# A change to a kernel

A Trainium2 kernel in raw Bass. Each change is traced through the code before it is run; then its result is given, and at the end why.

## The inputs

From the reference program:

~~~python
kernel_name = 'mk_seq_preln_d1_jaxref_r8_6cd500'
~~~

The reference program's inputs, by name, type and shape:

~~~text
L0_attn_x: float32 [4, 512, 256]
L0_attn_Wq: float32 [256, 256]
L0_attn_Wk: float32 [256, 256]
L0_attn_Wv: float32 [256, 256]
L0_attn_Wo: float32 [256, 256]
L0_attn_lq1: float32 [8]
L0_attn_lk1: float32 [8]
L0_attn_lq2: float32 [8]
L0_attn_lk2: float32 [8]
L0_ffn_router_weight: float32 [16, 256]
L0_ffn_e_bias: float32 [16]
L0_ffn_w_up: float32 [16, 256, 128]
L0_ffn_w_down: float32 [16, 128, 256]
L0_ffn_shared_up: float32 [256, 512]
L0_ffn_shared_down: float32 [512, 256]
~~~

## The kernel

This version passes the check below. Parts that the changes do not touch are left out, as marked.

~~~python
import math
from contextlib import ExitStack
from collections import namedtuple
import concourse.bass as bass
from concourse import mybir
F32 = mybir.dt.float32
F32R = mybir.dt.float32r
BF16 = mybir.dt.bfloat16
ALU = mybir.AluOpType
ACT = mybir.ActivationFunctionType
AX = mybir.AxisListType
P = 128
LAMBDA_INIT = 0.8 - 0.6 * math.exp(-0.3 * 12)
EPS = 1e-5
GROUPS = 4
MASKED = -2.0e38
FAR = -1.0e30
# ... lines 18 to 33 left out
def chained(eng, semaphore, base=0):
    count = [0]
    def link(ins):
        count[0] += 1
        ins.then_inc(semaphore, 1)
        eng.wait_ge(semaphore, base + count[0])
    link.count = count
    return link
# ... lines 42 to 47 left out
def entries(buf, first, n):
    return buf[:, bass.ds(first, n), :]
def entry(buf, at):
    return entries(buf, at, 1).rearrange("p a s -> p (a s)")
def load_kq(sp, D, K, S, i, j):
    rows = 3 * D.HD
    sp.dma_start(K.k_ring[0:3 * D.ROWS, j, :].bitcast(F32),
                 S.k[bass.ds(i, 1)].rearrange("g s c r t -> (g s c r) t").bitcast(F32)
                 ).then_inc(K.kq_loaded[j], 16)
    for s in range(D.SH):
        sp.dma_start(K.q_ring[s * rows:(s + 1) * rows, j, s, :].bitcast(F32),
                     S.q[bass.ds(i, 1), s].rearrange("g c r t -> (g c r) t").bitcast(F32)
                     ).then_inc(K.kq_loaded[j], 16)
def load_v(sp, K, S, i, j):
    sp.dma_start(K.v_ring[:, j].rearrange("p t h w -> p (t h w)"),
                 S.v[bass.ds(i, 1)].rearrange("g p w -> (g p) w")).then_inc(K.v_loaded[j], 16)
STEP_LOADS = 1 + 4
def project(nc, D, K, S):
    B, T, E, TB, KC, G, HD, VD, VW = D.B, D.T, D.E, D.TB, D.KC, D.G, D.HD, D.VD, D.VW
    made = {}
    with ExitStack() as st:
# ... lines 69 to 91 left out
        sems("passed x_loaded lam_loaded eps_set ident_set ones_set rings_set w_high w_low dve_step var_ready "
             "std_ready xn_ready xT_turned xTh_ready xTl_ready qk_done v_done ph_ready pl_ready "
             "v_copied parts_stored lam_dot lam_exped")
        M = named(made)
        LN_STEPS = 2 * TB
        STORED = (6 * KC + 1) * 16
        block = st.enter_context(nc.Block())
        @block.sync
        def _(sp):
            def load_x(b, slot):
                sp.dma_start(M.x[:, slot], S.x[bass.ds(b, 1)].rearrange("o (t p) e -> p (o t) e", p=P)
                             ).then_inc(M.x_loaded, 16)
            def store_parts(b, first=False):
                sp.wait_ge(M.ph_ready, 4 * b + 4)
                sp.wait_ge(M.pl_ready, 4 * b + 4 + 4)
                for m in range(KC):
                    steps = bass.ds(b * G + m * (G // KC), G // KC)
                    for dst, part, copies in ((S.q, m, (0, 0, 1)), (S.k, KC + m, (0, 1, 0))):
                        for c, low in enumerate(copies):
                            src = (M.part_l if low else M.part_h)[:, part, :]
                            sp.dma_start(dst[steps, :, c].rearrange("g s r t -> (g s) r t").bitcast(F32),
                                         src.bitcast(F32)).then_inc(M.parts_stored, 16)
                sp.wait_ge(M.v_copied, TB * b + TB + 4)
                sp.dma_start(S.v[bass.ds(b * G, G)].rearrange("g p w -> p g w"),
                             M.v[:, :].rearrange("p g t h w -> p g (t h w)")).then_inc(M.parts_stored, 16)
# ... lines 117 to 138 stand in the diff
            for n, w in enumerate((S.wq, S.wk, S.wv, S.wo)):
                act.dma_start(M.w_raw[:, n], w.rearrange("(c p) n -> p c n", p=P)).then_inc(w_loaded[n], 16)
            for n, v in enumerate((S.lq1, S.lk1, S.lq2, S.lk2)):
                act.dma_start(M.lam_in[:, n, :], v.partition_broadcast(P)).then_inc(M.lam_loaded, 16)
            act.wait_ge(M.eps_set, 1)
            def high(n):
                act.wait_ge(w_loaded[n], 16)
                act.copy(M.w_h[:, n] if n < 3 else K.wo_h[:, :, :], M.w_raw[:, n]).then_inc(M.w_high, 1)
            def spread(b):
# ... lines 148 to 155 left out
            def parts_high(b):
                act.wait_ge(M.parts_stored, STORED * b + 16)
# ... lines 158 to 172 left out
            with act.Fori(0, B - 1) as b:
# ... lines 174 to 176 left out
            turned_high(B - 1)
            parts_high(B - 1)
# ... lines 179 to 181 left out
        def _(pool):
            pool.sem_inc(M.parts_stored, 16)
# ... lines 184 to 203 left out
            pool.memset(K.k_ring[:, :, :].bitcast(F32), 1.0).then_inc(M.rings_set, 1)
            pool.memset(K.q_ring[:, :, :, :].bitcast(F32), 0.0).then_inc(M.rings_set, 1)
            low(3)
        @block.vector
        def _(dve):
            def x_tile(b, t):
                return M.x[:, bass.ds(b % 2, 1), t, :].rearrange("p o e -> p (o e)")
            def norm(b):
                dve.wait_ge(M.x_loaded, 16 * b + 16)
                stand(dve, M.passed)
                for t in range(TB):
                    dve.bn_stats(M.stats[:, t, :], x_tile(b, t)).then_inc(M.dve_step, 1)
                dve.wait_ge(M.dve_step, LN_STEPS * b + TB)
                stand(dve, M.passed)
                for t in range(TB):
                    dve.bn_aggr(M.mv[:, t, :], M.stats[:, t, :]).then_inc(
                        M.var_ready if t == TB - 1 else M.dve_step, 1)
                dve.wait_ge(M.std_ready, b + 1)
                dve.reciprocal(M.rstd[:, :], M.std[:, :]).then_inc(M.dve_step, 1)
                dve.wait_ge(M.dve_step, LN_STEPS * b + 2 * TB)
                dve.wait_ge(M.xT_turned, b + 1)
                for t in range(TB):
                    dve.tensor_scalar(M.xn[:, t, :], x_tile(b, t), M.mv[:, t, 0:1],
                                      M.rstd[:, t:t + 1], ALU.subtract, ALU.mult).then_inc(M.xn_ready, 1)
# ... lines 228 to 232 left out
            def parts_low(b):
                for c in range(4):
                    dve.wait_ge(M.ph_ready, 4 * b + c + 1)
                    dve.scalar_tensor_tensor(M.part_l[:, c, :], M.ps_qk[c][:, :],
                                             D.SCALE if c < KC else 1.0,
                                             M.part_h[:, c, :].bitcast(F32), ALU.mult,
                                             ALU.subtract).then_inc(M.pl_ready, 1)
            norm(0)
            with dve.Fori(0, B - 1) as b:
# ... lines 242 to 244 left out
            turned_low(B - 1)
            parts_low(B - 1)
            link = chained(dve, M.dve_step, LN_STEPS * B)
            dve.wait_ge(M.lam_loaded, 64)
            pairs = M.lam_in[:, :, :].rearrange("p (a two) d -> p a two d", two=2)
            link(dve.tensor_tensor(M.lam_pr[:, :, :], pairs[:, :, 0, :], pairs[:, :, 1, :], ALU.mult))
            dve.tensor_reduce(M.lam_sum[:, :], M.lam_pr[:, :, :], AX.X, ALU.add).then_inc(M.lam_dot, 1)
            dve.wait_ge(M.lam_exped, 1)
            link(dve.tensor_tensor(K.neg_lam[:, :], M.lam_exp[:, 1:2], M.lam_exp[:, 0:1], ALU.subtract))
            link(dve.tensor_scalar(K.neg_lam[:, :], K.neg_lam[:, :], -LAMBDA_INIT, None, ALU.add))
        @block.tensor
        def _(pe):
            pe.wait_ge(M.ident_set, 2)
            with pe.Fori(0, B) as b:
                pe.wait_ge(M.xn_ready, TB * b + TB)
# ... lines 260 to 267 left out
                for part in range(4):
                    n, m = part // KC, part % KC
                    if m == 0:
                        pe.wait_ge(M.w_low, n + 1)
                    for c in range(KC):
                        ins = matmul3(pe, M.ps_qk[part][:, :],
# ... lines 274 to 286 left out
def attend(nc, D, K, S):
    T, TB, VD, VW, SH, ROWS, HD, STEPS = D.T, D.TB, D.VD, D.VW, D.SH, D.ROWS, D.HD, D.STEPS
    RING, E, KC, NS, NX = D.RING, D.E, D.KC, D.NS, D.NX
    ROUNDS = STEPS // RING
    made = {}
    with ExitStack() as st:
# ... lines 293 to 299 left out
        tensor("first", [P, TB, 2, VD])
        tensor("second", [P, TB, 2, VD])
# ... lines 302 to 312 left out
        sems("passed masks_set pv_zeroed s_filled exp_done max_filled max_read max_step max_halves m_turned "
             "m_copied weights_high weights_low cut_done pv_stage pv_copied out_turned acc_stored recip_step recip_ready parts_ready mixed")
        M = named(made)
# ... lines 316 to 321 left out
        CHUNKS = 5
        WEIGHT_ROUNDS = NX // RING
        FILLS = [(3, [s]) for s in range(SH)] + [(2, [s]) for s in range(SH)] + [(1, [0, 1]), (1, [2, 3])] \
            + [(0, list(range(SH)))]
        NF = len(FILLS)
        block = st.enter_context(nc.Block())
        @block.sync
        def _(sp):
# ... lines 330 to 336 stand in the diff
                    sources = (S.w_up[e].rearrange("o a i -> (o a) i"), S.w_down[e].rearrange("o i e -> (o i) e"))
                sp.dma_start(up.rearrange("p (c i) -> p c i", c=KC), sources[0].rearrange("(c p) i -> p c i", p=P)
                             ).then_inc(weights_loaded[j % 2], 16)
                sp.dma_start(down, sources[1]).then_inc(weights_loaded[j % 2], 16)
            def load_max(i, j):
                sp.wait_ge(M.m_copied, i + 1)
                for s in range(SH):
                    sp.dma_start(K.q_ring[3 * ROWS:3 * ROWS + 2, j, s, :].bitcast(F32),
                                 M.m_rows[s::SH, j, :].bitcast(F32)).then_inc(m_loaded[j], 16)
            load_max(0, 0)
            def step(i, j, last=False, weights=True):
                if not (last and j > 0):
                    sp.wait_ge(M.pv_stage, 3 * i + 3)
                    load_v(sp, K, S, i + RING - 1, (j - 1) % RING)
                if not (last and j == RING - 1):
# ... lines 352 to 354 left out
                if not last:
                    sp.wait_ge(M.s_filled, CHUNKS * i + CHUNKS)
                    load_kq(sp, D, K, S, i + RING, j)
# ... lines 358 to 365 left out
            for j in range(RING):
                step(STEPS - RING + j, j, last=True, weights=False)
        @block.gpsimd
        def _(pool):
# ... lines 370 to 379 left out
                               channel_multiplier=1).then_inc(M.masks_set, 1)
            def split_low(n, j):
                at = entry(K.ffn_h, n), entry(K.ffn_l, n)
                pool.wait_ge(M.weights_high, n + 1)
                pool.tensor_tensor(at[1], M.weights[:, j % 2, :], at[0].bitcast(F32), ALU.subtract
                                   ).then_inc(M.weights_low, 1)
            def cut(view):
                pool.affine_select(out=view, in_=view, pattern=[[0, SH], [1, P]], compare_op=ALU.is_ge,
# ... lines 388 to 393 stand in the diff
                                       M.recip[:, j % 2, :, :, n].unsqueeze(3).to_broadcast([P, TB, 2, VD]),
                                       ALU.mult).then_inc(M.parts_ready, 1)
                pool.wait_ge(M.parts_ready, 2 * i + 2)
                pool.tensor_tensor(entry(K.attn, i), M.first[:, :, :, :].rearrange("p t h d -> p (t h d)"),
# ... lines 398 to 405 stand in the diff
                pool.wait_ge(M.exp_done, CHUNKS * i + 4 + 2)
                stand(pool, M.passed)
                tiles = M.probs[:, 2:4].rearrange("p u n q -> p (u n) q")
                cut(tiles[:, :, 0:P])
                cut(tiles[:, :, T - P:T])
                pool.wait_ge(M.exp_done, CHUNKS * i + 5 + 2)
# ... lines 412 to 417 stand in the diff
                step(j, j, first=j == 0)
            with pool.Fori(1, WEIGHT_ROUNDS) as r:
                for j in range(RING):
                    step(r * RING + j, j)
            with pool.Fori(WEIGHT_ROUNDS, ROUNDS) as r:
                for j in range(RING):
                    step(r * RING + j, j, weights=False)
            mix(STEPS - 1, RING - 1)
        @block.scalar
        def _(act):
# ... lines 428 to 432 left out
                act.wait_ge(M.s_filled, CHUNKS * i + u + 1)
                act.wait_ge(M.pv_stage, 3 * i + u // 2 + 1)
                act.activation(M.probs[:, u], M.ps_s[:, parity], ACT.Exp).then_inc(M.exp_done, 1)
            def copy_max(i, j):
                act.wait_ge(M.m_turned, i + 1)
                act.copy(M.m_rows[:, j, :], M.ps_turn[0][0:2 * SH, :]).then_inc(M.m_copied, 1)
            def copy_pv(i):
                act.wait_ge(M.pv_stage, 3 * i + 3 + 3)
# ... lines 441 to 447 stand in the diff
                exp(i, 0, (CHUNKS * j) % 2)
                exp(i, 1, (CHUNKS * j + 1) % 2)
                if not (last and j == RING - 1):
                    copy_max(i + 1, (j + 1) % RING)
                if not first:
                    copy_pv(i - 1)
                for u in range(2, CHUNKS):
                    exp(i, u, (CHUNKS * j + u) % 2)
                if weights:
                    split_high(i, j)
            r_turns = [0]
            copy_max(0, 0)
            for j in range(RING):
                step(j, j, first=j == 0)
            with act.Fori(1, WEIGHT_ROUNDS) as r:
                r_turns[0] = r
# ... lines 464 to 468 left out
            for j in range(RING):
                step(STEPS - RING + j, j, last=True, weights=False)
            copy_pv(STEPS - 1)
        @block.vector
        def _(dve):
            dve.sem_inc(M.max_read, 2)
            dve.sem_inc(M.acc_stored, 2)
            dve.sem_inc(M.mixed, 2)
            def reduce(i, j, f, first=False):
                tile, heads = FILLS[f]
                if f == 0 and not first:
# ... lines 480 to 485 left out
            def halves(i, first=False):
                dve.wait_ge(M.max_read, NF * i + NF + 2)
                if not first:
# ... lines 489 to 494 left out
            def store(i, j):
                dve.wait_ge(M.out_turned, i + 2)
                dve.wait_ge(M.mixed, i + 1)
# ... lines 498 to 502 left out
                r = M.recip[:, j % 2]
                dve.reciprocal(r.rearrange("p t h two -> p t (h two)"), M.sums_pv[:, j % 2, :, :, VD]
                               ).then_inc(M.recip_step, 1)
                dve.wait_ge(M.recip_step, i + 1)
                odd = r.rearrange("p t h two -> p (t h) two")[:, :, 1]
                dve.tensor_scalar(odd, odd, K.neg_lam[:, 0:1], None, ALU.mult).then_inc(M.recip_ready, 1)
            def step(i, j, first=False, last=False):
                ahead = not (last and j >= RING - 2)
# ... lines 511 to 517 stand in the diff
            for i in range(2):
                for f in range(NF):
                    reduce(i, i, f, first=i == 0)
                halves(i, first=i == 0)
            for j in range(RING):
                step(j, j, first=j == 0)
            with dve.Fori(1, ROUNDS - 1) as r:
                for j in range(RING):
                    step(r * RING + j, j)
            for j in range(RING):
                step(STEPS - RING + j, j, last=True)
            store(STEPS - 1, RING - 1)
        @block.tensor
        def _(pe):
# ... lines 532 to 535 left out
            def scores(i, j, u):
                parity = (CHUNKS * j + u) % 2
                if u == 0:
                    pe.wait_ge(m_loaded[j], 16 * SH * (rounds[0] + 1))
                pe.wait_ge(M.exp_done, CHUNKS * i + u + 1)
                for n, s, kb, col in chunk(u):
                    q0 = kb * P
                    ins = pe.matmul(M.ps_s[:, parity, n, col:col + T - q0],
                                    K.k_ring[:, j, q0:q0 + P], K.q_ring[:, j, s, q0:T],
                                    start=True, stop=True)
                ins.then_inc(M.s_filled, 1)
# ... lines 547 to 585 left out
            def step(i, j, first=False, last=False):
                ahead = not (last and j >= RING - 2)
# ... lines 588 to 591 left out
                        for f in fills:
                            maxima(i + 2, (j + 2) % RING, f)
                scores(i, j, 0)
                more(0)
                scores(i, j, 1)
                if not first:
                    pv(i - 1, (j - 1) % RING, 2)
                if not (last and j == RING - 1):
                    pe.wait_ge(M.m_copied, i + 1)
# ... lines 601 to 612 stand in the diff
                scores(i, j, 4)
                pv(i, j, 0)
                more(7, 8)
                pv(i, j, 1)
                more(9, 10)
            for i in range(2):
                pe.wait_ge(K.kq_loaded[i], 16 * STEP_LOADS)
                for f in range(NF):
                    maxima(i, i, f)
                if i == 0:
                    turn_max(0)
            for j in range(RING):
                step(j, j, first=j == 0)
# ... lines 626 to 630 left out
            for j in range(RING):
                step(STEPS - RING + j, j, last=True)
            pv(STEPS - 1, RING - 1, 2)
            pe.wait_ge(M.acc_stored, STEPS - 1 + 2)
            turn_out(STEPS - 1)
def experts(nc, D, K, S):
    B, T, E, TB, KC, G, VD, NE, NX, NS = D.B, D.T, D.E, D.TB, D.KC, D.G, D.VD, D.NE, D.NX, D.NS
    H = G * 2 * TB
    GS = NE // GROUPS
    made = {}
    with ExitStack() as st:
        tensor, banks, sems = allocator(nc, st, made, "experts_")
        tensor("x_sb", [P, B * TB, E])
        tensor("square", [P, H, VD])
# ... lines 645 to 656 left out
        tensor("rw_raw", [NE, E])
        tensor("rw_h", [P, KC, P], F32R)
        tensor("rw_l", [P, KC, P], F32R)
        tensor("logitsT", [NE, T])
        tensor("combT", [NE, T])
        tensor("score", [P, TB, NE])
        tensor("biased", [P, TB, NE])
        tensor("bias", [P, NE])
        tensor("pair_sums", [P, TB * GROUPS, 6])
        tensor("group_score", [P, TB, GROUPS])
        tensor("group_mask", [P, TB, GROUPS])
        tensor("top_val", [P, TB])
        tensor("top_key", [P, TB, NE])
        tensor("first_hot", [P, TB, NE])
        tensor("second_hot", [P, TB, NE])
        tensor("order", [P, NE])
        tensor("comb", [P, TB, NE])
# ... lines 674 to 685 left out
        sems("passed x_loaded router_loaded order_set rw_turned rw_high rw_low rw_zeroed "
             "squared mean_ready head_std_ready dve_step heads_normed heads_turned aTh_ready aTl_ready "
# ... lines 688 to 690 left out
        M = named(made)
        def half(b):
            return (b % 2) * T
        def later(what, b, n, last):
            if n < NX:
                what(b, n)
            elif not last:
# ... lines 698 to 700 left out
        def _(sp):
            sp.dma_start(M.rw_raw[:, :], S.router_w).then_inc(M.router_loaded, 16)
            sp.dma_start(M.bias[:, :], S.e_bias.partition_broadcast(P)).then_inc(M.router_loaded, 16)
            for b in range(B):
                if b:
                    sp.wait_ge(M.x_loaded, 16 * b)
                sp.dma_start(M.x_sb[:, b * TB:(b + 1) * TB, :], S.x[b].rearrange("(t p) e -> p t e", p=P)
                             ).then_inc(M.x_loaded, 16)
            def store_comb(b):
                sp.wait_ge(M.comb_copied, b + 2)
                sp.dma_start(S.comb[:, bass.ds(b * T, T)], M.combT[:, :]).then_inc(M.comb_stored, 16)
                sp.wait_ge(M.comb_stored, 16 * b + 32)
                stand(sp, M.passed)
            def load_weight(b, e):
                sp.wait_ge(M.weighted, NE * b + e + 1)
                sp.dma_start(M.weight[:, e % 4, :],
                             S.comb[e:e + 1, bass.ds(b * T, T)].rearrange("o t -> (o t)").partition_broadcast(P)
                             ).then_inc(weight_loaded[e % 4], 16)
            def store_out(b, pair):
                sp.wait_ge(M.y_ready, 2 * b + pair + 1 + 4)
                sp.dma_start(S.out.rearrange("b (t p) e -> p (b t) e", p=P)[:, bass.ds(b * TB + 2 * pair, 2), :],
                             M.y[:, pair]).then_inc(M.y_stored, 16)
            store_comb(0)
            def batch(b, first=False, last=False):
                for e in range(NE):
                    load_weight(b, e)
                    if e == 4 and not first:
                        store_out(b - 1, 0)
                        store_out(b - 1, 1)
                if not last:
                    store_comb(b + 1)
            batch(0, first=True)
            with sp.Fori(1, B - 1) as b:
                batch(b)
            batch(B - 1, last=True)
            store_out(B - 1, 0)
            store_out(B - 1, 1)
            sp.wait_ge(M.y_stored, 16 * 2 * B + 16)
        @block.gpsimd
        def _(pool):
# ... lines 741 to 749 left out
            def square(b):
                heads = entries(K.attn, b * G, G).rearrange("p g (x d) -> p (g x) d", d=VD)
                pool.tensor_tensor(M.square[:, :, :], heads, heads, ALU.mult).then_inc(M.squared, 1)
            def weigh(b, n):
# ... lines 754 to 756 left out
                pool.wait_ge(weight_loaded[e % 4], 16 * ((NE // 4) * b + e // 4 + 1))
                pool.wait_ge(M.low_done, k + 1)
                pool.tensor_tensor(M.act[:, n % 2, :], M.relu[:, n % 2, :], M.weight[:, e % 4, :],
                                   ALU.mult).then_inc(M.weighted, 1)
            square(0)
            pool.memset(M.rw_h[:, :, :].bitcast(F32), 0.0).then_inc(M.rw_zeroed, 1)
            pool.memset(M.rw_l[:, :, :].bitcast(F32), 0.0).then_inc(M.rw_zeroed, 1)
            for e in range(NE):
# ... lines 765 to 774 stand in the diff
        @block.scalar
        def _(act):
            act.sem_inc(M.low_done, 2)
            act.sem_inc(M.down_done, 2)
            act.sem_inc(M.act_done, 2)
            act.sem_inc(M.out_turned, 2)
            def head_spread(b):
                act.wait_ge(M.mean_ready, b + 1)
# ... lines 783 to 796 left out
            def copy_logits(b):
                act.wait_ge(M.logits_done, b + 1)
                act.copy(M.logitsT[:, :], M.ps_x[0][0:NE, :]).then_inc(M.logits_copied, 1)
            def score(b):
                act.wait_ge(M.logits_turned, b + 1)
                act.activation(M.score[:, :, :].rearrange("p t e -> p (t e)"),
                               M.ps_x[1][:, 0:TB * NE], ACT.Sigmoid).then_inc(M.scored, 1)
            def copy_comb(b):
                act.wait_ge(M.comb_turned, b + 2)
                act.wait_ge(M.comb_stored, 16 * b + 16)
                act.copy(M.combT[:, :], M.ps_x[0][0:NE, :]).then_inc(M.comb_copied, 1)
# ... lines 808 to 824 left out
            act.copy(M.rw_h[:, :, 0:NE], M.ps_x[0][:, 0:KC * NE].rearrange("p (c e) -> p c e", c=KC)
# ... lines 826 to 830 left out
            copy_logits(0)
            score(0)
            copy_comb(0)
            relu(0, 0)
            relu(0, 1)
            high(0, 0)
            def batch(b, last=False):
                for n in range(NX):
# ... lines 839 to 857 stand in the diff
                batch(b)
            batch(B - 1, last=True)
        @block.vector
        def _(dve):
            ROUTER_STEPS = 35
            STEPS = 4 + 2 * TB + ROUTER_STEPS
            def mean_square(b):
                dve.wait_ge(M.squared, b + 1)
                dve.tensor_reduce(M.mean_sq[:, :], M.square[:, :, :], AX.X, ALU.add).then_inc(M.mean_ready, 1)
            def norm_heads(b):
                link = chained(dve, M.dve_step, STEPS * b)
                dve.wait_ge(M.head_std_ready, b + 1)
                link(dve.reciprocal(M.head_rstd[:, :], M.head_std[:, :]))
                link(dve.tensor_scalar(M.head_rstd[:, :], M.head_rstd[:, :], 1.0 - LAMBDA_INIT, None, ALU.mult))
                dve.wait_ge(M.rows_turned, b + 1)
                heads = entries(K.attn, b * G, G).rearrange("p g (t h d) -> p g t h d", t=TB, d=VD)
                scale = M.head_rstd[:, :].rearrange("p (g t h) -> p g t h", t=TB, h=2)
                for t in range(TB):
                    dve.tensor_tensor(M.normed[:, t, :].rearrange("p (g h d) -> p g h d", g=G, d=VD),
                                      heads[:, :, t], scale[:, :, t].unsqueeze(3).to_broadcast([P, G, 2, VD]),
                                      ALU.mult).then_inc(M.heads_normed, 1)
            def heads_low(b):
                for c in range(KC):
                    dve.wait_ge(M.aTh_ready, KC * b + c + 1)
                    dve.tensor_tensor(M.aT_l[:, c, :], M.ps_t[c][:, :], M.aT_h[:, c, :].bitcast(F32),
                                      ALU.subtract).then_inc(M.aTl_ready, 1)
            def add_rows(b):
                base = STEPS * b + 2
                dve.wait_ge(M.x_loaded, 16 * b + 16)
                dve.wait_ge(M.projected, b + 1)
                for pair in range(2):
                    rows = entries(M.x_sb, b * TB + 2 * pair, 2).rearrange("p t e -> p (t e)")
                    dve.tensor_tensor(rows, rows, M.ps_x[pair][:, :], ALU.add).then_inc(M.dve_step, 1)
                dve.wait_ge(M.dve_step, base + 2)
                stand(dve, M.passed)
                for t in range(TB):
                    dve.bn_stats(M.stats[:, t, :], entry(M.x_sb, b * TB + t)).then_inc(M.dve_step, 1)
                dve.wait_ge(M.dve_step, base + 2 + TB)
                stand(dve, M.passed)
                for t in range(TB):
                    dve.bn_aggr(M.mv[:, t, :], M.stats[:, t, :]).then_inc(
                        M.var_ready if t == TB - 1 else M.dve_step, 1)
            def norm_rows(b):
                dve.wait_ge(M.std_ready, b + 1)
                dve.reciprocal(M.rstd[:, :], M.std[:, :]).then_inc(M.dve_step, 1)
                dve.wait_ge(M.dve_step, STEPS * b + 4 + 2 * TB)
                dve.wait_ge(M.heads_turned, b + 1)
                for t in range(TB):
                    dve.tensor_scalar(M.normed[:, t, :], entry(M.x_sb, b * TB + t), M.mv[:, t, 0:1],
                                      M.rstd[:, t:t + 1], ALU.subtract, ALU.mult).then_inc(M.rows_normed, 1)
# ... lines 908 to 911 left out
                    dve.tensor_tensor(M.xT_l[:, c, at], M.ps_t[c][:, :], M.xT_h[:, c, at].bitcast(F32),
                                      ALU.subtract).then_inc(M.xTl_ready, 1)
            def over(x, n):
                return x[:, :].unsqueeze(2).to_broadcast([P, TB, n])
            def top(link, vals, n, hot):
                key = M.top_key[:, :, 0:n]
                link(dve.tensor_reduce(M.top_val[:, :], vals, AX.X, ALU.max))
                link(dve.tensor_tensor(key, vals, over(M.top_val, n), ALU.is_equal))
# ... lines 920 to 935 stand in the diff
                                           M.bias[:, :].unsqueeze(1).to_broadcast([P, TB, NE]), ALU.add))
                    s = M.biased[:, :, :].rearrange("p t (g k) -> p (t g) k", g=GROUPS)
                    for at, d in ((0, 1), (3, 2), (5, 3)):
                        link(dve.tensor_tensor(M.pair_sums[:, :, at:at + GS - d], s[:, :, 0:GS - d],
# ... lines 940 to 962 stand in the diff
            def activate(b, n):
                k = NX * b + n
                if n < NS:
                    dve.wait_ge(M.relu_done, k + 1 + 2)
                    dve.wait_ge(M.low_done, k + 1)
                    left = M.relu[:, n % 2, :]
                else:
                    dve.wait_ge(M.weighted, NE * b + n - NS + 1 + 4)
                    left = M.act[:, n % 2, :]
                dve.tensor_tensor(M.act[:, n % 2, :], left, M.relu[:, n % 2, :], ALU.mult
# ... lines 973 to 979 left out
            def add_out(b, pair):
# ... lines 981 to 983 left out
                dve.tensor_tensor(M.y[:, pair].rearrange("p t e -> p (t e)"),
                                  rows.rearrange("p t e -> p (t e)"), M.ps_t[pair][:, :], ALU.add
                                  ).then_inc(M.y_ready, 1)
            dve.sem_inc(M.high_done, 2)
            dve.wait_ge(M.rw_high, 1)
            dve.tensor_tensor(M.rw_l[:, :, 0:NE], M.ps_x[0][:, 0:KC * NE].rearrange("p (c e) -> p c e", c=KC),
                              M.rw_h[:, :, 0:NE].bitcast(F32), ALU.subtract).then_inc(M.rw_low, 1)
            mean_square(0)
            norm_heads(0)
            heads_low(0)
            add_rows(0)
            norm_rows(0)
# ... lines 996 to 1002 stand in the diff
            low(0, 0)
            def batch(b, first=False, last=False):
                for n in range(NX):
                    later(low, b, n + 1, last)
                    later(activate, b, n + 2, last)
                    if n == 1 and not first:
# ... lines 1009 to 1028 stand in the diff
            batch(B - 1, last=True)
            add_out(B - 1, 0)
            add_out(B - 1, 1)
        @block.tensor
        def _(pe):
            def turn_heads(b):
                pe.wait_ge(M.heads_normed, TB * b + TB)
                pe.wait_ge(M.y_ready, 2 * b + 2)
                turn(M.heads_turned)
            def turn_rows(b):
                pe.wait_ge(M.rows_normed, TB * b + TB)
                turn(M.rows_turned)
            def turn(semaphore):
# ... lines 1042 to 1046 left out
            def project_heads(b):
                pe.wait_ge(M.aTl_ready, KC * b + KC)
                pe.wait_ge(M.comb_copied, b + 1)
                for t in range(TB):
                    for c in range(KC):
                        ins = matmul3(pe, M.ps_x[t // 2][:, (t % 2) * E:(t % 2 + 1) * E],
                                      [x[:, c, t * P:(t + 1) * P] for x in (M.aT_h, M.aT_l)],
                                      [w[:, c, :] for w in (K.wo_h, K.wo_l)],
                                      start=c == 0, stop=c == KC - 1)
                ins.then_inc(M.projected, 1)
# ... lines 1057 to 1064 left out
            def turn_logits(b):
                pe.wait_ge(M.logits_copied, b + 1)
                stand(pe, M.passed)
                for t in range(TB):
                    ins = pe.transpose(M.ps_x[1][:, t * NE:(t + 1) * NE],
                                       M.logitsT[:, t * P:(t + 1) * P], K.ident[0:NE, 0:NE])
                ins.then_inc(M.logits_turned, 1)
            def turn_comb(b):
                pe.wait_ge(M.comb_ready, b + 1)
                for t in range(TB):
                    ins = pe.transpose(M.ps_x[0][0:NE, t * P:(t + 1) * P], M.comb[:, t, :], K.ident[:, :])
# ... lines 1076 to 1102 left out
            for c in range(KC):
                ins = pe.transpose(M.ps_x[0][:, c * NE:(c + 1) * NE], M.rw_raw[:, c * P:(c + 1) * P],
                                   K.ident[0:NE, 0:NE])
            ins.then_inc(M.rw_turned, 1)
            turn_heads(0)
            pe.wait_ge(M.rw_low, 1)
            project_heads(0)
            turn_rows(0)
            logits(0)
            turn_logits(0)
            up(0, 0)
            up(0, 1)
            turn_comb(0)
            def batch(b, first=False, last=False):
                for n in range(NX):
                    later(up, b, n + 2, last)
# ... lines 1119 to 1135 stand in the diff
            with pe.Fori(1, B - 1) as b:
                batch(b)
            batch(B - 1, last=True)
            turn_out(B - 1, 0)
            turn_out(B - 1, 1)
def layer_kernel(nc, x, wq, wk, wv, wo, lq1, lk1, lq2, lk2, router_w, e_bias, w_up, w_down,
                 shared_up, shared_down, out):
    D, S = Shapes(), Tensors()
    kept = {}
    D.B, D.T, D.E = x.shape
    D.HD = lq1.shape[0]
    D.VD = 2 * D.HD
    D.VW = D.VD + 1
    D.KC = D.E // P
    D.TB = D.T // P
    D.SH = 4
    D.ROWS = D.SH * D.HD
    D.G = D.E // D.ROWS
    D.STEPS = D.B * D.G
    D.NE = router_w.shape[0]
    D.NS = shared_up.shape[1] // P
    D.NX = D.NS + D.NE
    D.SCALE = D.HD ** -0.5
    assert D.KC == 2 and D.TB == 4 and D.ROWS == 32 and w_up.shape[2] == P and D.STEPS % 4 == 0 and D.NS == 4 and D.B == 4
    S.x, S.wq, S.wk, S.wv, S.wo, S.lq1, S.lk1, S.lq2, S.lk2 = x, wq, wk, wv, wo, lq1, lk1, lq2, lk2
    S.router_w, S.e_bias, S.w_up, S.w_down = router_w, e_bias, w_up, w_down
    S.shared_up, S.shared_down, S.out = shared_up, shared_down, out
    D.RING = 4
    S.q = nc.dram_tensor("q_halves", [D.STEPS, D.SH, 3, D.HD, D.T], F32R, kind="Internal").ap()
    S.k = nc.dram_tensor("k_halves", [D.STEPS, D.SH, 3, D.HD, D.T], F32R, kind="Internal").ap()
    S.v = nc.dram_tensor("values", [D.STEPS, P, D.TB * 2 * D.VW], F32, kind="Internal").ap()
    S.comb = nc.dram_tensor("comb_rows", [D.NE, D.B * D.T], F32, kind="Internal").ap()
    with ExitStack() as ctx:
        tensor, _, _ = allocator(nc, ctx, kept)
        tensor("attn", [P, D.STEPS, D.TB * 2 * D.VD])
# ... lines 1171 to 1177 left out
        with ExitStack() as attention:
# ... lines 1179 to 1184 left out
            K = named(kept)
            project(nc, D, K, S)
            attend(nc, D, K, S)
        experts(nc, D, K, S)
# ... lines 1189 to 1207 left out
~~~

## The check

Each version is built for the chip and then run in the instruction-level simulator with its race detector on. The run must end, and the outputs must be finite and agree with the reference within bounds. A version can fail by a data race, a semaphore race, a deadlock, NaN or inf, wrong values, a read of memory that it has not written, or a refusal by the build. The simulator fills memory that was never written with NaN and refuses most reads of bytes that still belong to an earlier tile.

## Change 1, to the kernel above

~~~diff
--- before.py
+++ after.py
@@ -117,22 +117,18 @@
             load_x(0, 0)
             sp.wait_ge(M.x_loaded, 16)
             load_x(1, 1)
-            store_parts(0)
-            sp.wait_ge(M.parts_stored, STORED + 16)
-            sp.wait_ge(M.rings_set, 2)
-            for j in range(D.RING):
-                load_kq(sp, D, K, S, j, j)
-                if j < D.RING - 1:
-                    load_v(sp, K, S, j, j)
-            sp.wait_ge(M.x_loaded, 32)
-            sp.wait_ge(M.xn_ready, TB)
-            load_x(2, 0)
-            store_parts(1)
-            sp.wait_ge(M.x_loaded, 48)
-            sp.wait_ge(M.xn_ready, 2 * TB)
-            load_x(3, 1)
-            store_parts(2)
-            store_parts(3)
+            for b in range(B):
+                if b < B - 2:
+                    sp.wait_ge(M.x_loaded, 16 * (b + 2))
+                    sp.wait_ge(M.xn_ready, TB * (b + 1))
+                    load_x(b + 2, b % 2)
+                store_parts(b)
+                if b == 2:
+                    sp.wait_ge(M.rings_set, 2)
+                    for j in range(D.RING):
+                        load_kq(sp, D, K, S, j, j)
+                        if j < D.RING - 1:
+                            load_v(sp, K, S, j, j)
             sp.wait_ge(M.parts_stored, STORED * B + 16)
         @block.scalar
         def _(act):
@@ -330,7 +326,7 @@
             def load_weights(n, j):
                 sp.wait_ge(M.weights_low, n + 1)
                 up, down = M.weights[:, j % 2, 0:E], M.weights[:, j % 2, E:2 * E]
-                if j is n:
+                if isinstance(n, int):
                     sources = S.shared_up[:, n * P:(n + 1) * P], S.shared_down[n * P:(n + 1) * P, :]
                 else:
                     e = bass.ds(n - NS, 1)
@@ -388,6 +384,7 @@
                                    fill=0.0, base=0, channel_multiplier=-1).then_inc(M.cut_done, 1)
             def mix(i, j):
                 pool.wait_ge(M.recip_ready, i + 1)
+                pool.wait_ge(M.mixed, i + 2)
                 pv = M.sums_pv[:, j % 2].rearrange("p t (h two) w -> p t h two w", two=2)
                 for n, o in enumerate((M.first, M.second)):
                     pool.tensor_tensor(o[:, :, :, :], pv[:, :, :, n, 0:VD],
@@ -398,8 +395,6 @@
                                    M.second[:, :, :, :].rearrange("p t h d -> p (t h d)"), ALU.add
                                    ).then_inc(M.mixed, 1)
             def step(i, j, first=False, weights=True):
-                if not first:
-                    mix(i - 1, (j - 1) % RING)
                 pool.wait_ge(M.exp_done, CHUNKS * i + 2 + 2)
                 stand(pool, M.passed)
                 cut(M.probs[:, 0:2].rearrange("p u n q -> p (u n) q")[:, :, 0:P])
@@ -412,6 +407,8 @@
                 stand(pool, M.passed)
                 halves = M.probs[:, 4].rearrange("p n (a q) -> p (n a) q", a=2)
                 cut(halves[:, :, 0:P])
+                if not first:
+                    mix(i - 1, (j - 1) % RING)
                 if weights:
                     split_low(i, j)
             for j in range(RING):
@@ -441,7 +438,7 @@
                 act.wait_ge(M.out_turned, i + 1)
                 act.copy(M.pv_copy[:, :], M.ps_pv[0][:, :]).then_inc(M.pv_copied, 1)
             def split_high(n, j):
-                turn = n // 2 if j is n else r_turns[0] * (RING // 2) + j // 2
+                turn = n // 2 if isinstance(n, int) else r_turns[0] * (RING // 2) + j // 2
                 act.wait_ge(weights_loaded[j % 2], 32 * (turn + 1))
                 act.copy(entry(K.ffn_h, n), M.weights[:, j % 2, :]).then_inc(M.weights_high, 1)
             def step(i, j, first=False, last=False, weights=True):
@@ -511,7 +508,7 @@
                 for f in range(NF):
                     if ahead:
                         reduce(i + 2, (j + 2) % RING, f)
-                    if f == 1 and not first:
+                    if f == 3 and not first:
                         store(i - 1, (j - 1) % RING)
                 if ahead:
                     halves(i + 2)
@@ -601,12 +598,12 @@
                     pe.wait_ge(M.acc_stored, i + 1)
                     turn_max(i + 1)
                 more(1, 2)
+                scores(i, j, 2)
                 if not first:
                     if not (last and j == RING - 1):
                         pe.wait_ge(M.m_copied, i + 2)
                     pe.wait_ge(M.acc_stored, i + 1)
                     turn_out(i - 1)
-                scores(i, j, 2)
                 more(3, 4)
                 scores(i, j, 3)
                 more(5, 6)
@@ -765,10 +762,10 @@
                 pool.memset(M.order[:, e:e + 1], float(NE - e)).then_inc(M.order_set, 1)
             def batch(b, last=False):
                 for n in range(NX):
+                    if n == 0 and not last:
+                        square(b + 1)
                     if n >= NS:
                         weigh(b, n)
-                    if n == 5 and not last:
-                        square(b + 1)
             with pool.Fori(0, B - 1) as b:
                 batch(b)
             batch(B - 1, last=True)
@@ -839,19 +836,19 @@
                     later(relu, b, n + 2, last)
                     later(high, b, n + 1, last)
                     if not last:
-                        if n == 6:
+                        if n == 0:
                             head_spread(b + 1)
-                        if n == 8:
+                        if n == 3:
                             heads_high(b + 1)
-                        if n == 11:
+                        if n == 5:
                             spread(b + 1)
-                        if n == 12:
+                        if n == 7:
                             rows_high(b + 1)
-                        if n == 13:
+                        if n == 9:
                             copy_logits(b + 1)
-                        if n == 14:
+                        if n == 10:
                             score(b + 1)
-                        if n == 16:
+                        if n == 17:
                             copy_comb(b + 1)
                 copy_out(b)
             with act.Fori(0, B - 1) as b:
@@ -920,16 +917,17 @@
                 link(dve.tensor_tensor(key, key, M.order[:, 0:n].unsqueeze(1).to_broadcast([P, TB, n]), ALU.mult))
                 link(dve.tensor_reduce(M.top_val[:, :], key, AX.X, ALU.max))
                 link(dve.tensor_tensor(hot, key, over(M.top_val, n), ALU.is_equal))
-            def top2(link, vals, n, hots):
-                first, second = (h[:, :, 0:n] for h in hots)
-                top(link, vals, n, first)
-                link(dve.scalar_tensor_tensor(vals, first, FAR, vals, ALU.mult, ALU.add))
-                top(link, vals, n, second)
-                link(dve.tensor_tensor(first, first, second, ALU.add))
+            def top_one(link, vals, n, hot):
+                top(link, vals, n, hot)
+                link(dve.scalar_tensor_tensor(vals, hot, FAR, vals, ALU.mult, ALU.add))
+            def top_other(link, vals, n, hot, both):
+                top(link, vals, n, hot)
+                link(dve.tensor_tensor(both, both, hot, ALU.add))
             def route(b, part):
-                done = [0, 6, 19][part]
+                done = [0, 6, 12, 19, 25, 31][part]
                 link = chained(dve, M.dve_step, STEPS * b + 4 + 2 * TB + done)
-                hots = (M.first_hot, M.second_hot)
+                groups = [hot[:, :, 0:GROUPS] for hot in (M.first_hot, M.second_hot)]
+                chosen, other = M.first_hot[:, :, :], M.second_hot[:, :, :]
                 if part == 0:
                     dve.wait_ge(M.scored, b + 1)
                     link(dve.tensor_tensor(M.biased[:, :, :], M.score[:, :, :],
@@ -940,23 +938,24 @@
                                                s[:, :, d:GS], ALU.add))
                     link(dve.tensor_reduce(M.group_score[:, :, :].rearrange("p t g -> p (t g)"),
                                            M.pair_sums[:, :, :], AX.X, ALU.max))
-                    assert link.count[0] == 5
                     link(dve.tensor_copy(M.group_mask[:, :, :], M.group_score[:, :, :]))
                 elif part == 1:
-                    top2(link, M.group_mask[:, :, :], GROUPS, hots)
+                    top_one(link, M.group_mask[:, :, :], GROUPS, groups[0])
+                elif part == 2:
+                    top_other(link, M.group_mask[:, :, :], GROUPS, groups[1], groups[0])
                     link(dve.tensor_tensor(
                         M.biased[:, :, :].rearrange("p t (g k) -> p t g k", g=GROUPS),
                         M.biased[:, :, :].rearrange("p t (g k) -> p t g k", g=GROUPS),
-                        M.first_hot[:, :, 0:GROUPS].unsqueeze(3).to_broadcast([P, TB, GROUPS, GS]), ALU.mult))
-                    assert link.count[0] == 13
+                        groups[0].unsqueeze(3).to_broadcast([P, TB, GROUPS, GS]), ALU.mult))
+                elif part == 3:
+                    top_one(link, M.biased[:, :, :], NE, chosen)
+                elif part == 4:
+                    top_other(link, M.biased[:, :, :], NE, other, chosen)
                 else:
-                    top2(link, M.biased[:, :, :], NE, hots)
-                    chosen = M.first_hot[:, :, :]
                     link(dve.tensor_tensor(chosen, chosen, M.score[:, :, :], ALU.mult))
                     link(dve.tensor_reduce(M.top_val[:, :], chosen, AX.X, ALU.add))
                     link(dve.tensor_scalar(M.top_val[:, :], M.top_val[:, :], 1e-20, None, ALU.add))
-                    dve.reciprocal(M.top_val[:, :], M.top_val[:, :]).then_inc(M.dve_step, 1)
-                    dve.wait_ge(M.dve_step, STEPS * b + 4 + 2 * TB + done + 16)
+                    link(dve.reciprocal(M.top_val[:, :], M.top_val[:, :]))
                     dve.wait_ge(M.comb_turned, b + 1)
                     dve.tensor_tensor(M.comb[:, :, :], chosen, over(M.top_val, NE), ALU.mult
                                       ).then_inc(M.comb_ready, 1)
@@ -996,7 +995,7 @@
             rows_low(0)
             dve.wait_ge(M.order_set, NE)
             dve.wait_ge(M.router_loaded, 32)
-            for part in range(3):
+            for part in range(6):
                 route(0, part)
             activate(0, 0)
             activate(0, 1)
@@ -1009,20 +1008,20 @@
                         add_out(b - 1, 0)
                         add_out(b - 1, 1)
                     if not last:
+                        if n == 0:
+                            mean_square(b + 1)
+                        if n == 2:
+                            norm_heads(b + 1)
+                        if n == 3:
+                            heads_low(b + 1)
+                        if n == 5:
+                            add_rows(b + 1)
                         if n == 6:
-                            mean_square(b + 1)
+                            norm_rows(b + 1)
                         if n == 7:
-                            norm_heads(b + 1)
-                        if n == 8:
-                            heads_low(b + 1)
-                        if n == 10:
-                            add_rows(b + 1)
-                        if n == 11:
-                            norm_rows(b + 1)
-                        if n == 12:
                             rows_low(b + 1)
-                        if n in (14, 15, 16):
-                            route(b + 1, n - 14)
+                        if 11 <= n < 17:
+                            route(b + 1, n - 11)
             batch(0, first=True)
             with dve.Fori(1, B - 1) as b:
                 batch(b)
@@ -1119,17 +1118,17 @@
                     if not first and n < 2:
                         turn_out(b - 1, n)
                     if not last:
+                        if n == 3:
+                            turn_heads(b + 1)
+                        if n == 5:
+                            project_heads(b + 1)
                         if n == 7:
-                            turn_heads(b + 1)
+                            turn_rows(b + 1)
                         if n == 9:
-                            project_heads(b + 1)
-                        if n == 12:
-                            turn_rows(b + 1)
-                        if n == 13:
                             logits(b + 1)
-                        if n == 14:
+                        if n == 10:
                             turn_logits(b + 1)
-                        if n == 17:
+                        if n == 18:
                             turn_comb(b + 1)
                     down(b, n)
             batch(0, first=True)
~~~

### Trace

**1. Inventory of the diff.**
- project/sync: the x loads move ahead of each `store_parts`. The `parts_stored` wait before the first `load_kq`/`load_v` is removed, and those loads move after `store_parts(2)`. Touches M.x slots, S.q/S.k/S.v and the rings.
- `load_weights` and `split_high`: the test `j is n` becomes `isinstance(n, int)`.
- `mix`: gains `wait_ge(M.mixed, i + 2)` and moves behind the cuts in the pool step. Touches first, second, recip, sums_pv.
- DVE `store` moves from f == 1 to f == 3; PE `scores(i, j, 2)` moves ahead of `turn_out(i - 1)`.
- experts/pool: `square(b + 1)` moves from n == 5, after `weigh`, to n == 0. Touches M.square and squared.
- experts/act, DVE, PE: the preparation of batch b+1 moves earlier; copy_comb and turn_comb move one trip later.
- `route`: three parts become six. Touches dve_step, first_hot, second_hot, top_key.

**2. x loads, B = 4, TB = 4.** At b=0 the waits are x_loaded 32 and xn_ready 4, then `load_x(2, 0)`. At b=1 they are 48 and 8, then `load_x(3, 1)`. xn_ready 4 means that all four tensor_scalars of norm(0) have read slot 0, and 8 means the same for slot 1. norm(1) needs x_loaded 32, and both early loads have been issued by then. These waits need no store, so no printed line forms a cycle here.

**3. Do the ring loads read S.k, S.q and S.v before the stores land?** The explicit wait `STORED + 16` is gone. `store_parts(2)` still waits `ph_ready >= 12`. The act work that feeds ph_ready for batch 2 is in `parts_high(2)`, which starts with `parts_stored >= STORED * 2 + 16`. The pool gives 16 and only batches 0 and 1 have been stored, each STORED = 13*16, so that wait needs every one of their increments. G = 256/32 = 8, so steps 0..3 lie in batch 0. The loads are ordered through ph_ready, and rings_set 2 remains. The increment of ph_ready itself is in lines left out.

**4. The `isinstance` test.** In the visible call `split_high(i, j)` the first round passes i = j in 0..3, both ints. Later rounds pass r*RING + j, a loop expression. Int steps at the end have weights=False. Both tests therefore agree for `split_high`. The calls of `load_weights` are left out; nothing printed shows an offset.

**5. `mix` and the new wait.** mixed starts at 2 from the DVE. mix(0) waits 2; mix(5) waits 7 = 2 + 5 earlier mixes; mix(31) waits 33 = 2 + 31. Each wait is met by the preceding mix, so first and second are free to be rewritten.
store(i) waits mixed i+1, which is mix(i-2), the last reader of slot j%2. In step i the DVE's store(i-1) therefore needs mix(i-3), at the end of pool step i-2. That mix needs store(i-3) in DVE step i-2. Dependences point backward only.

**6. Do `store` at f == 3 and the PE order deadlock?** PE scores(i, 2) waits exp_done 5i+3, met by exp(i,0) with the preset of 2 implied by the pool's counts. exp(i,0) precedes copy_max and copy_pv on act. turn_out(i-1) waits acc_stored i+1, which is store(i-2), from the DVE's previous step. Fills 3 and 4 come after turn_out on PE, and DVE reduces fill 3 before waiting out_turned for that same turn_out. No cycle. The cuts wait only on exp_done, so pv(i,0) is not held by mix(i-1).

**7. `route` counts.** Part 0: 1+3+1+1 = 6. `top` has 5 links, so top_one is 6 and brings 12. top_other plus the mask multiply is 7, giving 19. Then 6 gives 25, 6 gives 31, and the last part's 4 give 35. This equals ROUTER_STEPS and matches the list [0, 6, 12, 19, 25, 31]. The group views are the same 0:4 slices as `h[:, :, 0:n]`. The prologue runs all six parts, and 11 <= n < 17 gives parts 0..5.

**8. Does `square(b + 1)` at n == 0 still follow the reader of M.square?** The writer is:
`pool.tensor_tensor(M.square[:, :, :], heads, heads, ALU.mult).then_inc(M.squared, 1)`
The function is printed whole and holds no wait. The reader is `mean_square(b)`: `dve.wait_ge(M.squared, b + 1)`, then a tensor_reduce over M.square. Any order from that read back to the next write must come from earlier pool waits.

Middle trip, b=1: the pool has finished weigh(0,19), which waited `low_done >= 20`, that is low(0,17) with the preset of 2. DVE issues low(0,17) at n=16, long after mean_square(1) at n=0. DVE had also waited head_std_ready in norm_heads(1) at n=2, and that depends on mean_ready. This trip is ordered.

First trip, b=0: the pool runs `square(0)`, the two memsets of rw_h and rw_l, the NE memsets of order, and enters `Fori(0, B - 1)`. At n=0 the first instruction is now square(1). No wait stands between square(0) and square(1). Formerly weigh(0,4) and weigh(0,5) came first, and `low_done >= k + 1` at k=4 and k=5 meant low(0,2) and low(0,3), behind mean_square(0) on DVE. The move drops exactly that cover.

DVE reaches mean_square(0) only after `dve.wait_ge(M.rw_high, 1)`, which depends on PE's transpose of the router weights and act's copy. Nothing that DVE signals after the read is waited on by the pool before square(1). The pool loop is a loop of one engine and shows no barrier. The write of M.square for batch 1 and the read for batch 0 are therefore unordered. The two squares also write the same bytes with only the memsets between them.

**9. Remaining schedule, briefly.** act n=17 copy_comb waits for PE n=18 turn_comb. PE gets there with down(b,17), fed by high and low (17) at n=16 on act and DVE, both earlier. heads_high at act n=3 meets turn_heads at PE n=3. project_heads at PE n=5 follows heads_low at DVE n=3 and feeds add_rows at DVE n=5. turn_rows and rows_high meet at n=7. logits and copy_logits meet at 9, turn_logits and score at 10, route starts at 11. No deadlock appears in the printed lines.

**10. Weighing.** Steps 2 to 7 and 9 give no printed failure. Step 8 leaves a write-after-read conflict on M.square in the first trip, independent of timing since no semaphore path exists. A race detector should report it before output values are compared, though the values could also be wrong, as batch 0's mean squares might come from batch 1. The forecast is a data race between square(1) on the pool and mean_square(0) on DVE.

Verdict before the run: it fails with a data race (chance of passing: 5 in 100).

### Result

The version failed with a data race.

~~~text
RaceCondition: Single-core race (core 0)
WRITE(experts_square) without proper synchronization with prior op READ(experts_square) which is DVE instruction #594, but this WRITE is only synchronized with DVE instructions through #592.
Prior Instruction I-4839 : DVE TensorReduce wait:S[experts_squared]>=1 out=[dt.float32@experts_mean_sq_set:[[64, 128], [1, 64]]] in=[dt.float32@experts_square_set:[[1024, 128], [16, 64], [1, 16]]] op=AluOpType.add axis=AxisListType.X  update:S[experts_mean_ready]++1
Current Instruction I-4258 :  PL TensorTensor out=[dt.float32@experts_square_set:[[1024, 128], [1, 1024]]] in=[dt.float32@attn_set:R[Pool_tmp_4267][[4096, 128], [1, 1024]], dt.float32@attn_set:R[Pool_tmp_4267][[4096, 128], [1, 1024]]] op=AluOpType.mult  update:S[experts_squared]++1
~~~

## Trying a fix

Step 8 found it: Pool I-4258 is square(1), writing experts_square. DVE I-4839, instruction #594 waiting for experts_squared 1, is mean_square(0); the write is ordered only through DVE #592. The repair is to make Pool wait for mean_ready b + 1 before square(b + 1).

~~~diff
--- before.py
+++ after.py
@@ -764,4 +764,5 @@
                 for n in range(NX):
                     if n == 0 and not last:
+                        pool.wait_ge(M.mean_ready, b + 1)
                         square(b + 1)
                     if n >= NS:
~~~

The increment of mean_ready sits on the tensor_reduce that reads M.square, so the wait closes the conflict and also separates successive increments of squared. No cycle is visible: mean_square(0) is in the prologue and mean_square(b) otherwise runs in trip b - 1. The printed chains for head_std, score, comb and the normed tiles look ordered. What remains is a fault in left-out lines that this race hid, so passing is likely. Chance of passing: 88 in 100.

The patched version passed the check.

The pass confirms that the wait closes the race on `M.square` and that no other fault surfaced behind it; the patched version was not run on a chip. The patch cures the fault: it waits for the one read that has to come first. It gives up only the overlap of `square(b + 1)` with `mean_square(b)`, which a single buffer does not allow. Every moved call keeps its new place, and the printed code shows no second place to mend.

## Why change 1 failed

A buffer may be rewritten only once its last reader has completed, and between two engines that order needs a wait, or a chain of waits, that leads back to the read's completion. That follows from the architecture page of the Trainium skill: engines run in parallel and are ordered only by semaphores. In the passing kernel the waits of `weigh(0, 4)` and `weigh(0, 5)` gave that order, on `low_done` and on `weight_loaded`; likely so, as `low`, the `k` of `weigh` and the preset of `comb_copied` are left out. A chip could be harmed too, since batch 0's mean squares could be taken from batch 1 (not run).

The trace in hindsight. Step 8 decided it, and its counts hold: with the preset of 2, `low_done >= 5` means `low(0, 2)`, and 20 means `low(0, 17)`. Its sentence "The move drops exactly that cover" is too narrow: the same `weigh` calls also wait on `weight_loaded`, whose loads follow `store_comb(0)`, and that leads back through `comb_copied`, `comb_turned` and `comb_ready` to the DVE after `mean_square(0)`. The move drops all the waits of these `weigh` calls, so the verdict stands.

Several closings rested on left-out lines: `ph_ready` in step 3, the `load_weights` calls in step 4, the `out_turned` preset behind "that same turn_out" in step 6, `low` and the `k` of `weigh` in step 8, and the `down` waits in step 9. The pass of the patched version, which keeps the other moves, settles the doubts of steps 3, 4, 6 and 9 for the simulator. It does not settle the one of step 8, because the added wait now gives the order whatever `low_done` counts.

To carry over. When a producer is moved earlier in a loop, list the waits it now overtakes and check on every trip, the first included, that some remaining wait or chain of waits still orders it behind the last reader of the bytes it rewrites.
